# A change to a kernel

A Trainium2 kernel in Tile for eight cores. Each change is traced through the code before it is run; then its result is given, and at the end why.

## The reference

~~~python
import numpy as np
import jax
import jax.numpy as jnp
def _softmax(x, axis=-1):
    return jax.nn.softmax(x, axis=axis)
def _gelu(x):
    return jax.nn.gelu(x, approximate=True)
def _silu(x):
    return jax.nn.silu(x)
def _sigmoid(x):
    return jax.nn.sigmoid(x)
def _layernorm(x, axis=-1, eps=1e-5):
    m = jnp.mean(x, axis=axis, keepdims=True)
    v = jnp.var(x, axis=axis, keepdims=True)
    return (x - m) / jnp.sqrt(v + eps)
def _scatter_add(tgt, idx, src, axis=0):
    return tgt.at[idx].add(src)
def _segment_sum(src, seg, n):
    return jax.ops.segment_sum(src, seg, n)
kernel_name = 'mk_adj_resnorm_d2_adj_512_2768ad'
def setup_float32(seed: int = 0):
    np.random.seed(seed)
    _w = jnp.asarray
    def _rec_inputs():
        import jax
        import jax.numpy as jnp
        _gk = jax.random.key(0)
        x = -0.0003929 + 0.9999 * jax.random.normal(jax.random.fold_in(_gk, 1), (128, 128, 512), jnp.float32)
        _a = jax.random.bernoulli(jax.random.fold_in(_gk, 2), 0.0625, (128, 128, 128))
        _a = jnp.logical_or(_a, jnp.swapaxes(_a, -1, -2))
        _a = jnp.logical_or(_a, jnp.eye(128, dtype=bool))
        _af = _a.astype(jnp.float32)
        _af = _af * jax.random.uniform(jax.random.fold_in(_gk, 3), (128, 128, 128), jnp.float32, 0.05, 1)
        adj = _af
        return x, adj
    x, adj = _rec_inputs()
    def _L0_gnn_setup():
        import jax, jax.numpy as jnp
        import numpy as np
        EPS = 1e-06
        key = jax.random.key(0)
        k1, k2, k3 = jax.random.split(key, 3)
        B, N, F, O = (8, 4096, 512, 512)
        x = jax.random.normal(k1, (B, N, F), dtype=jnp.float32)
        adj = jax.random.uniform(k2, (B, N, N), dtype=jnp.float32)
        W = jax.random.normal(k3, (O, 2 * F), dtype=jnp.float32) * (1.0 / np.sqrt(2 * F))
        return {'x': x, 'adj': adj, 'W': W}
    _L0_gnn_all = _L0_gnn_setup()
    _L0_gnn_in = {k: v for k, v in _L0_gnn_all.items() if k in ('W', )}
    del _L0_gnn_all
    def _L1_gnn_setup():
        import jax, jax.numpy as jnp
        import numpy as np
        B, N, F_IN, F_HID, F_OUT = (32, 1024, 512, 512, 512)
        def _gcn_layer(x, adj, W, b):
            support = jnp.einsum('bnf,fh->bnh', x, W)
            return jnp.einsum('bnm,bmh->bnh', adj, support) + b
        key = jax.random.key(0)
        ks = jax.random.split(key, 8)
        def xavier(k, fan_in, fan_out):
            bound = float(np.sqrt(6.0 / (fan_in + fan_out)))
            return jax.random.uniform(k, (fan_in, fan_out), jnp.float32, -bound, bound)
        return {'batch_graph': jax.random.normal(ks[0], (B, N, F_IN), jnp.float32), 'adj': jax.random.uniform(ks[1], (B, N, N), jnp.float32), 'W1': xavier(ks[2], F_IN, F_HID), 'b1': jnp.zeros((F_HID,), jnp.float32), 'W2': xavier(ks[3], F_HID, F_HID), 'b2': jnp.zeros((F_HID,), jnp.float32), 'W3': xavier(ks[4], F_HID, F_OUT), 'b3': jnp.zeros((F_OUT,), jnp.float32)}
    _L1_gnn_all = _L1_gnn_setup()
    _L1_gnn_in = {k: v for k, v in _L1_gnn_all.items() if k in ('W1', 'b1', 'W2', 'b2', 'W3', 'b3', )}
    del _L1_gnn_all
    return {
        "x": x,
        "adj": adj,
        "L0_gnn_W": _L0_gnn_in["W"],
        "L1_gnn_W1": _L1_gnn_in["W1"],
        "L1_gnn_b1": _L1_gnn_in["b1"],
        "L1_gnn_W2": _L1_gnn_in["W2"],
        "L1_gnn_b2": _L1_gnn_in["b2"],
        "L1_gnn_W3": _L1_gnn_in["W3"],
        "L1_gnn_b3": _L1_gnn_in["b3"],
    }
def reference_float32(x, adj, L0_gnn_W, L1_gnn_W1, L1_gnn_b1, L1_gnn_W2, L1_gnn_b2, L1_gnn_W3, L1_gnn_b3):
    import jax
    import jax.numpy as jnp
    def _L0_gnn_ref(x, adj, W):
        import jax, jax.numpy as jnp
        import numpy as np
        EPS = 1e-06
        deg = jnp.sum(adj, axis=-1, keepdims=True)
        agg = jnp.einsum('bij,bjf->bif', adj, x) / jnp.maximum(deg, EPS)
        cat = jnp.concatenate([x, agg], axis=2)
        out = jnp.einsum('bnf,of->bno', cat, W)
        return jax.nn.relu(out)
    def _L1_gnn_ref(batch_graph, adj, W1, b1, W2, b2, W3, b3):
        import jax, jax.numpy as jnp
        import numpy as np
        B, N, F_IN, F_HID, F_OUT = (32, 1024, 512, 512, 512)
        def _gcn_layer(x, adj, W, b):
            support = jnp.einsum('bnf,fh->bnh', x, W)
            return jnp.einsum('bnm,bmh->bnh', adj, support) + b
        x = jax.nn.relu(_gcn_layer(batch_graph, adj, W1, b1))
        x = jax.nn.relu(_gcn_layer(x, adj, W2, b2))
        out = _gcn_layer(x, adj, W3, b3)
        return out
    x = _layernorm(x + _L0_gnn_ref(x, adj, L0_gnn_W), axis=-1)
    x = _layernorm(x + _L1_gnn_ref(x, adj, L1_gnn_W1, L1_gnn_b1, L1_gnn_W2, L1_gnn_b2, L1_gnn_W3, L1_gnn_b3), axis=-1)
    return x
def setup_inputs():
    return {k: jnp.asarray(v).astype(jnp.bfloat16) for k, v in setup_float32(0).items()}
def reference(**inputs):
    out = reference_float32(**{k: v.astype(jnp.float32) for k, v in inputs.items()})
    return jax.tree.map(lambda v: v.astype(jnp.bfloat16), out)
~~~

## The kernel

This version passes the check below.

~~~python
import concourse.bass as bass
import concourse.tile as tile
from contextlib import ExitStack
from concourse import mybir
from concourse.masks import make_identity
from concourse.replica_groups import get_cc_xor_peer_info
BF = mybir.dt.bfloat16
F32 = mybir.dt.float32
ACTF = mybir.ActivationFunctionType
ALU = mybir.AluOpType
ET = mybir.EngineType
NB, N, F, KB = 16, 128, 512, 4
LAST, TAIL = 11, 1
def input_shard_spec():
    return {
        "x": (("core_a", "core_b", "hbm"), None, None),
        "adj": (("core_a", "core_b", "hbm"), None, None),
    }
class Plan:
    LAT = {("P", "A"): 210, ("P", "D"): 210, ("A", "P"): 180, ("D", "P"): 180, ("A", "D"): 190, ("D", "A"): 230,
           ("D", "D"): 130, ("A", "A"): 130, ("P", "P"): 0, ("D", "G"): 250, ("G", "D"): 250}
    BIAS = 250
    SLACK = {"P": 40, "A": 100, "D": 100, "G": 100}
    def __init__(self):
        self.tasks = []
    def add(self, prio, engines, emit, deps=(), bank=0, frees=0, at=0):
        prio = (self.base(prio[0]) + prio[1],) + tuple(prio[2:])
        t = dict(id=len(self.tasks), prio=prio, engines=engines, emit=emit, deps=[d for d in deps if d is not None],
                 bank=bank, frees=frees, at=at, done=None, eng=None)
        self.tasks.append(t)
        return t
    @staticmethod
    def base(b):
        return 10 * min(b, LAST) + TAIL * max(0, b - LAST)
    def run(self, banks=8):
        free = {"P": 0.0, "A": 0.0, "D": 0.0, "G": 0.0}
        avail = [0.0] * banks
        todo = list(self.tasks)
        order = []
        while todo:
            best = None
            for t in todo:
                if any(d["done"] is None for d in t["deps"]):
                    continue
                if t["bank"] and not avail:
                    continue
                cand = None
                for e, dur in t["engines"].items():
                    s = max(free[e], t["at"])
                    for d in t["deps"]:
                        s = max(s, d["done"] + self.LAT.get((d["eng"], e), 150))
                    if t["bank"]:
                        s = max(s, min(avail))
                    key = (s + dur + (self.BIAS if e == "D" and len(t["engines"]) > 1 else 0), s, e, dur)
                    if cand is None or key < cand:
                        cand = key
                if cand is None:
                    continue
                _, s, e, dur = cand
                key = (max(s, free[e] + self.SLACK[e]), t["prio"], s)
                if best is None or key < best[0]:
                    best = (key, t, e, s, dur)
            assert best is not None, "no task can start"
            _, t, e, s, dur = best
            if t["bank"]:
                avail.remove(min(avail))
            t["done"], t["eng"], t["start"] = s + dur, e, s
            free[e] = s + dur
            if t["frees"]:
                avail.append(s + dur + 180)
            todo.remove(t)
            order.append(t)
        self.end = max(t["done"] for t in order)
        order.sort(key=lambda t: (t["start"], t["id"]))
        return order
def kernel(tc, ins, outs):
    nc = tc.nc
    x, adj, w0 = ins["x"], ins["adj"], ins["L0_gnn_W"]
    ws = [ins["L1_gnn_W%d" % i] for i in (1, 2, 3)]
    bs = [ins["L1_gnn_b%d" % i] for i in (1, 2, 3)]
    out = outs[0]
    with ExitStack() as es:
        const = es.enter_context(tc.sbuf_pool(name="const", bufs=1))
        work = es.enter_context(tc.sbuf_pool(name="work", bufs=3))
        small = es.enter_context(tc.sbuf_pool(name="small", bufs=6))
        psum = es.enter_context(tc.psum_pool(name="psum", bufs=8))
        x_sb = const.tile([N, NB, F], BF, name="x_sb")
        w0_sb = [[work.tile([N, F], BF, name="w0_sb", tag="h", bufs=4), work.tile([N, F], BF, name="w0_sb", tag="h3" if ob < 3 else "s3")] for ob in range(4)]
        w_sb = [const.tile([N, KB, F], BF, name="w%d_sb" % i) for i in (1, 2, 3)]
        b_sb = const.tile([N, 2, KB], BF, name="b_sb")
        b_f = const.tile([N, 2, KB], F32, name="b_f")
        b3_row = const.tile([N, F], BF, name="b3_row")
        ident = const.tile([N, N], BF, name="ident")
        fold = const.tile([N, 4, 32], F32, name="fold")
        eps = const.tile([N, 1], F32, name="eps")
        w0t = const.tile([N, 8, F], BF, name="w0t")
        adjT = const.tile([N, NB, N], BF, name="adjT")
        adjnT = const.tile([N, NB, N], BF, name="adjnT")
        recv = const.tile([N, 7, NB, F], BF, name="recv")
        make_identity(nc, ident[:])
        nc.vector.memset(eps[:], 1e-5)
        clock = [1900.0]
        at = {}
        aps, xps = {}, {}
        def arrive(cost, key):
            clock[0] += max(cost, 370)
            at[key] = clock[0] + 900
        def load_adj(q):
            aps[q] = work.tile([N, 4, 4, 32], BF, name="ap", tag="ap", bufs=4)
            for c in range(4):
                nc.sync.dma_start(out=aps[q][c * 32:(c + 1) * 32],
                                  in_=adj[4 * q:4 * q + 4, :, c * 32:(c + 1) * 32].rearrange("b (u n) f -> n b u f", u=4))
                arrive(224, ("ap", q))
        def load_xp(b):
            xps[b // 2] = work.tile([N, 2, 4, N], BF, name="xp", tag="xp", bufs=3)
            for i in range(4):
                nc.sync.dma_start(out=xps[b // 2][i * 32:(i + 1) * 32],
                                  in_=x[b:b + 2, :, i * N:(i + 1) * N].rearrange("b (j n) f -> n b j f", j=4))
                arrive(364, ("xp", b))
            at["xp", b + 1] = at["xp", b]
        def load_x(a, b):
            nc.sync.dma_start(out=x_sb[:, a:b, :], in_=x[a:b].rearrange("b n f -> n b f"))
            for k in range(a, b):
                arrive(395, ("x", k))
        def load_w(i):
            nc.sync.dma_start(out=w_sb[i][:], in_=ws[i].rearrange("(k p) h -> p k h", p=N))
            arrive(1580, ("w", i))
        for i in range(2):
            nc.gpsimd.dma_start(out=b_sb[:, i, :], in_=bs[i].rearrange("(k p) -> p k", p=N))
        nc.gpsimd.dma_start(out=b3_row[:], in_=bs[2][None, :].to_broadcast([N, F]))
        load_x(0, 1)
        load_adj(0)
        for half in range(2):
            for ob in range(4):
                nc.scalar.dma_start(out=w0_sb[ob][half][:], in_=w0[ob * N:(ob + 1) * N, half * F:(half + 1) * F])
                arrive(380, ("w0", half, ob))
        load_x(1, 2)
        load_xp(2)
        load_x(2, 4)
        load_w(0)
        load_adj(1)
        load_xp(4)
        load_x(4, 6)
        load_w(1)
        load_w(2)
        load_adj(2)
        load_adj(3)
        load_xp(6)
        load_x(6, 8)
        load_xp(8)
        load_x(8, 10)
        load_xp(10)
        load_x(10, 12)
        load_xp(12)
        load_x(12, 14)
        load_xp(14)
        load_x(14, 16)
        plan = Plan()
        T = {}
        def ps(dt=F32):
            return psum.tile([N, 512 if dt == F32 else 1024], dt, name="ps", tag="ps")
        def cp(eng, o, i):
            if eng == "A":
                nc.scalar.copy(out=o, in_=i)
            else:
                nc.vector.tensor_copy(out=o, in_=i)
        CP = {"A": 478, "D": 598}
        X = mybir.AxisListType.X
        def misc(e):
            nc.vector.tensor_copy(out=b_f[:], in_=b_sb[:])
        def warm(e, n):
            scr = ps()
            for _ in range(n):
                nc.tensor.matmul(scr[:], lhsT=w0t[:, 7, :N], rhs=w0t[:, 7, :], start=True, stop=True)
        nc.vector.memset(w0t[:, 7, :], 0.0)
        t = plan.add((-1, 0), {"P": 4000}, lambda e: warm(e, 10), bank=1, frees=1, at=1000)
        T["warm2"] = plan.add((-1, 0), {"P": 1000}, lambda e: warm(e, 3), [t], bank=1, frees=1, at=5700)
        T["bias"] = plan.add((3, 0), {"D": 100}, misc, at=8000)
        def mkfold(e):
            nc.vector.reduce_sum(out=fold[:, 0, :], in_=ident[:].rearrange("p (q c) -> p c q", q=4), axis=X)
            for c in range(1, 4):
                nc.vector.tensor_copy(out=fold[:, c, :], in_=fold[:, 0, :])
        T["fold"] = plan.add((0, 0), {"D": 500}, mkfold, at=1700)
        for q in range(4):
            st = {}
            def adjt(e, q=q):
                nc.vector.transpose(out=adjT[:, 4 * q:4 * q + 4, :].rearrange("p b n -> p (b n)"),
                                    in_=aps[q][:].rearrange("p b u f -> p (b u f)"))
            def part(e, q=q, st=st):
                st["pd"] = small.tile([N, 16], F32, name="pd", tag="pd", bufs=2)
                nc.vector.reduce_sum(out=st["pd"][:], in_=aps[q][:].rearrange("p b u f -> p (b u) f"), axis=X)
            def degp(e, st=st):
                st["p"] = ps()
                nc.tensor.matmul(st["p"][:, :16], lhsT=fold[:].rearrange("p a b -> p (a b)"), rhs=st["pd"][:], start=True, stop=True)
            def clampd(e, st=st):
                st["rp"] = small.tile([N, 16], F32, name="rp", tag="rp", bufs=2)
                nc.vector.tensor_scalar(out=st["rp"][:], in0=st["p"][:, :16], scalar1=1e-6, scalar2=None, op0=ALU.max)
            def recd(e, st=st):
                nc.vector.reciprocal(st["rp"][:], st["rp"][:])
            def scale(e, q=q, st=st):
                st["apn"] = work.tile([N, 16, 32], BF, name="apn", tag="apn", bufs=1)
                eng = nc.gpsimd if e == "G" else nc.vector
                eng.tensor_tensor(out=st["apn"][:], in0=aps[q][:].rearrange("p b u f -> p (b u) f"),
                                  in1=st["rp"][:, :, None].to_broadcast([N, 16, 32]), op=ALU.mult)
            def adjnt(e, q=q, st=st):
                nc.vector.transpose(out=adjnT[:, 4 * q:4 * q + 4, :].rearrange("p b n -> p (b n)"),
                                    in_=st["apn"][:].rearrange("p u f -> p (u f)"))
            pr = (q, -1)
            t = plan.add(pr, {"D": 602}, part, at=at["ap", q])
            t = plan.add(pr, {"P": 300}, degp, [t, T["fold"]], bank=1)
            t = plan.add(pr, {"D": 80}, clampd, [t], frees=1)
            t = plan.add(pr, {"D": 80}, recd, [t])
            t = plan.add(pr, {"G": 1105} if q else {"D": 602}, scale, [t])
            T["adjnT", q] = plan.add(pr, {"D": 602}, adjnt, [t])
            T["adjT", q] = plan.add((2 * q, 2), {"D": 602}, adjt, at=at["ap", q])
        T["w0t"] = {}
        w0p = {}
        def permute(o, i, e):
            cp(e, o.rearrange("p (c i f) -> p c i f", c=4, i=4), i.rearrange("p (i c f) -> p c i f", i=4, c=4))
        for ob in range(4):
            def perm(e, ob=ob):
                w0p[ob] = work.tile([N, F], BF, name="w0p", tag="x1b", bufs=4)
                permute(w0p[ob][:], w0_sb[ob][0][:], e)
            T["w0p", ob] = plan.add((0, 1, -1), {"D": 263, "A": 530}, perm, at=at["w0", 0, ob])
        for k2 in range(4):
            st = {}
            def pw(e, k2=k2, st=st):
                st["p"] = ps(BF)
                for kk in range(2):
                    k = k2 * 2 + kk
                    for ob in range(4):
                        src = (w0p[ob] if k < 4 else w0_sb[ob][1])[:, k % 4 * N:(k % 4 + 1) * N]
                        nc.tensor.transpose(st["p"][:, kk * 512 + ob * N: kk * 512 + (ob + 1) * N], src, ident[:])
            pt = plan.add((0, 1, k2), {"P": 600}, pw, [T["w0p", ob] for ob in range(4)] if k2 < 2 else [], bank=1, at=at["w0", k2 // 2, 3])
            def ew(e, k2=k2, st=st):
                cp(e, w0t[:, 2 * k2:2 * k2 + 2, :].rearrange("p a b -> p (a b)"), st["p"][:])
            T["w0t"][k2] = plan.add((0, 1, k2), {"A": 900, "D": 1130}, ew, [pt], frees=1)
        def layernorm(b, stage, h, dst, deps, st, halves=1):
            def stats(e):
                st["st"] = small.tile([N, 6], F32, name="st", tag="st%d" % stage)
                nc.vector.bn_stats(out=st["st"][:], in_=h()[:])
            def aggr(e):
                st["mv"] = small.tile([N, 2], F32, name="mv", tag="mv%d" % stage)
                nc.vector.bn_aggr(out=st["mv"][:], in_=st["st"][:])
            def sq(e):
                st["rs"] = small.tile([N, 2], F32, name="rs", tag="rs%d" % stage)
                nc.scalar.activation(out=st["rs"][:, 0:1], in_=st["mv"][:, 1:2], func=ACTF.Sqrt, bias=eps[:])
            def rec(e):
                nc.vector.reciprocal(st["rs"][:, 0:1], st["rs"][:, 0:1])
            def shift(e):
                nc.vector.scalar_tensor_tensor(out=st["rs"][:, 1:2], in0=st["mv"][:, 0:1], scalar=-1.0, in1=st["rs"][:, 0:1],
                                               op0=ALU.mult, op1=ALU.mult)
            def norm(e, c):
                w = F // halves
                if e == "A":
                    nc.scalar.activation(out=dst(c), in_=h()[:, c * w:(c + 1) * w], func=ACTF.Identity,
                                         bias=st["rs"][:, 1:2], scale=st["rs"][:, 0:1])
                else:
                    nc.vector.tensor_scalar(out=dst(c), in0=h()[:, c * w:(c + 1) * w], scalar1=st["mv"][:, 0:1],
                                            scalar2=st["rs"][:, 0:1], op0=ALU.subtract, op1=ALU.mult)
            t = plan.add((b, stage, 0), {"D": 602}, stats, deps)
            t = plan.add((b, stage, 1), {"D": 75}, aggr, [t])
            t = plan.add((b, stage, 2), {"A": 95}, sq, [t])
            t = plan.add((b, stage, 3), {"D": 81}, rec, [t])
            t2 = plan.add((b, stage, 4), {"D": 75}, shift, [t])
            for c in range(halves):
                tn = plan.add((b, stage, 5), {"D": 322, "A": 530} if halves == 1 else {"DA"[c]: 330}, lambda e, c=c: norm(e, c), [t2])
            return tn
        SPLIT = {NB - 1: 2}
        for b in range(NB):
            st = {}
            q = b // 4
            def dep(name, back):
                return T.get((name, b - back))
            def xt(e, b=b, st=st):
                st["xT"] = work.tile([N, KB, N], BF, name="xT", tag="xT", bufs=4)
                nc.vector.transpose(out=st["xT"][:].rearrange("p c (j n) -> p c j n", j=4),
                                    in_=xps[b // 2][:, b % 2].rearrange("p j (c f) -> p c j f", c=4))
            def xperm(e, b=b, st=st):
                st["xq"] = work.tile([N, F], BF, name="xq", tag="aT")
                permute(st["xq"][:], x_sb[:, b, :], e)
            def pxt(e, b=b, st=st):
                st["px"] = ps(BF)
                for fb in range(KB):
                    nc.tensor.transpose(st["px"][:, fb * N:(fb + 1) * N], st["xq"][:, fb * N:(fb + 1) * N], ident[:])
            def ext(e, st=st):
                st["xT"] = work.tile([N, KB, N], BF, name="xT", tag="xT", bufs=4)
                cp(e, st["xT"][:].rearrange("p k n -> p (k n)"), st["px"][:, :F])
            if b < 2:
                txt = plan.add((b, 0), {"D": 263, "A": 530}, xperm, at=at["x", b])
                txt = plan.add((b, 0), {"P": 270}, pxt, [txt], bank=1)
                txt = plan.add((b, 0), CP, ext, [txt], frees=1)
            else:
                txt = plan.add((b, 0), {"D": 602}, xt, [dep("l0", 4)], at=at["xp", b])
            def pcat(e, b=b, st=st):
                st["pc"] = ps()
                for fb in range(KB):
                    nc.tensor.matmul(st["pc"][:, fb * N:(fb + 1) * N], lhsT=x_sb[:, b, fb * N:(fb + 1) * N],
                                     rhs=adjnT[:, b, :], start=True, stop=True)
            pt = plan.add((b, 1), {"P": 262}, pcat, [T["adjnT", q]], bank=1, at=at["x", b])
            def ecat_(e, st=st):
                st["ag"] = work.tile([N, KB, N], BF, name="ag", tag="ag")
                cp(e, st["ag"][:].rearrange("p a c -> p (a c)"), st["pc"][:])
            ecat = plan.add((b, 1), CP, ecat_, [pt, dep("l0", 3)], frees=1)
            def pl0a(e, st=st):
                st["pl"] = ps()
                for fb in range(KB):
                    nc.tensor.matmul(st["pl"][:], lhsT=st["xT"][:, fb, :], rhs=w0t[:, fb, :], start=(fb == 0), stop=False)
            def pl0b(e, st=st):
                for fb in range(KB):
                    nc.tensor.matmul(st["pl"][:], lhsT=st["ag"][:, fb, :], rhs=w0t[:, 4 + fb, :], start=False, stop=(fb == 3))
            tl = plan.add((b, 2), {"P": 1052}, pl0a, [txt, T["w0t"][0], T["w0t"][1]], bank=1)
            T["l0", b] = plan.add((b, 2), {"P": 1052}, pl0b, [ecat, tl, T["w0t"][2], T["w0t"][3]])
            def h0(e, b=b, st=st):
                st["h"] = work.tile([N, F], BF, name="h", tag="h", bufs=4)
                nc.vector.scalar_tensor_tensor(out=st["h"][:], in0=st["pl"][:], scalar=0.0, in1=x_sb[:, b, :], op0=ALU.max, op1=ALU.add)
            T["h0", b] = plan.add((b, 2), {"D": 602}, h0, [T["l0", b], dep("n0", 4)], frees=1)
            def x1dst(c, st=st):
                st["x1"] = work.tile([N, F], BF, name="x1", tag="x1")
                return st["x1"][:]
            T["n0", b] = layernorm(b, 3, lambda st=st: st["h"], x1dst, [T["h0", b], dep("a1", 3)], st)
            def x1b(e, st=st):
                st["x1b"] = work.tile([N, F], BF, name="x1b", tag="x1b", bufs=4)
                nc.vector.tensor_tensor(out=st["x1b"][:], in0=st["x1"][:], in1=b3_row[:], op=ALU.add)
            tx1b = plan.add((b + 1, 3), {"D": 335}, x1b, [T["n0", b], dep("h3", 4)], at=8000)
            T["x1b", b] = tx1b
            def pa1(e, b=b, st=st):
                st["pa"] = ps()
                for fb in range(KB):
                    nc.tensor.matmul(st["pa"][:, fb * N:(fb + 1) * N], lhsT=st["x1"][:, fb * N:(fb + 1) * N], rhs=adjT[:, b, :],
                                     start=True, stop=True)
            T["a1", b] = plan.add((b, 4), {"P": 264}, pa1, [T["n0", b], T["adjT", q]], bank=1)
            def ea1(e, st=st):
                st["aT"] = work.tile([N, KB, N], BF, name="aT", tag="aT")
                cp(e, st["aT"][:].rearrange("p k n -> p (k n)"), st["pa"][:])
            ta = plan.add((b, 4), CP, ea1, [T["a1", b], dep("h1", 3)], frees=1)
            def ph1(e, st=st):
                st["ph"] = ps()
                for hb in range(KB):
                    for fb in range(KB):
                        nc.tensor.matmul(st["ph"][:, hb * N:(hb + 1) * N], lhsT=w_sb[0][:, fb, hb * N:(hb + 1) * N], rhs=st["aT"][:, fb, :],
                                         start=(fb == 0), stop=(fb == 3))
            T["h1", b] = plan.add((b, 5), {"P": 1056}, ph1, [ta], bank=1, at=at["w", 0])
            def relu(e, key, layer, src, st=st):
                st[key] = work.tile([N, KB, N], BF, name=key, tag=key)
                for hb in range(KB):
                    if e == "A":
                        nc.scalar.activation(out=st[key][:, hb, :], in_=st[src][:, hb * N:(hb + 1) * N], func=ACTF.Relu,
                                             bias=b_f[:, layer, hb:hb + 1])
                    else:
                        nc.vector.tensor_scalar(out=st[key][:, hb, :], in0=st[src][:, hb * N:(hb + 1) * N],
                                                scalar1=b_f[:, layer, hb:hb + 1], scalar2=0.0, op0=ALU.add, op1=ALU.max)
            RELU = {"A": 640, "D": 1040}
            th = plan.add((b, 5), RELU, lambda e, r=relu: r(e, "hT", 0, "ph"), [T["h1", b], T["bias"], dep("s2", 3)], frees=1)
            def ps2(e, st=st):
                st["p2"] = ps()
                for fb in range(KB):
                    nc.tensor.matmul(st["p2"][:], lhsT=st["hT"][:, fb, :], rhs=w_sb[1][:, fb, :], start=(fb == 0), stop=(fb == 3))
            T["s2", b] = plan.add((b, 6), {"P": 1052}, ps2, [th], bank=1, at=at["w", 1])
            def es2(e, st=st):
                st["s2"] = work.tile([N, F], BF, name="s2", tag="s2")
                cp(e, st["s2"][:], st["p2"][:])
            t2 = plan.add((b, 6), CP, es2, [T["s2", b], dep("h2", 3)], frees=1)
            def ph2(e, b=b, st=st):
                st["pg"] = ps()
                for hb in range(KB):
                    nc.tensor.matmul(st["pg"][:, hb * N:(hb + 1) * N], lhsT=st["s2"][:, hb * N:(hb + 1) * N], rhs=adjT[:, b, :],
                                     start=True, stop=True)
            T["h2", b] = plan.add((b, 7), {"P": 264}, ph2, [t2], bank=1)
            tg = plan.add((b, 7), RELU, lambda e, r=relu: r(e, "h2T", 1, "pg"), [T["h2", b], dep("s3", 3)], frees=1)
            def ps3(e, st=st):
                st["p3"] = ps()
                for fb in range(KB):
                    nc.tensor.matmul(st["p3"][:], lhsT=st["h2T"][:, fb, :], rhs=w_sb[2][:, fb, :], start=(fb == 0), stop=(fb == 3))
            T["s3", b] = plan.add((b, 8), {"P": 1052}, ps3, [tg], bank=1, at=at["w", 2])
            def es3(e, st=st):
                st["s3"] = work.tile([N, F], BF, name="s3", tag="s3")
                cp(e, st["s3"][:], st["p3"][:])
            t3 = plan.add((b, 8), CP, es3, [T["s3", b], dep("z3", 3)], frees=1)
            def pz3(e, b=b, st=st):
                if b < NB - 1:
                    st["pz"] = ps()
                nc.tensor.matmul(st["pz"][:], lhsT=adjT[:, b, :], rhs=st["s3"][:], start=(b < NB - 1), stop=True)
            if b == NB - 1:
                def px1b(e, st=st):
                    st["pz"] = ps()
                    nc.tensor.matmul(st["pz"][:], lhsT=ident[:], rhs=st["x1b"][:], start=True, stop=False)
                tp = plan.add((b, 8), {"P": 263}, px1b, [tx1b, T["s3", b]], bank=1)
                T["z3", b] = plan.add((b, 9), {"P": 263}, pz3, [t3, tp])
                layernorm(b, 10, lambda st=st: st["pz"], lambda c, b=b, w=F // 2: x_sb[:, b, c * w:(c + 1) * w],
                          [T["z3", b]], {}, 2)
                continue
            T["z3", b] = plan.add((b, 9), {"P": 263}, pz3, [t3], bank=1)
            def h3(e, st=st):
                st["h3"] = work.tile([N, F], BF, name="h3", tag="h3")
                nc.vector.tensor_tensor(out=st["h3"][:], in0=st["pz"][:], in1=st["x1b"][:], op=ALU.add)
            T["h3", b] = plan.add((b, 9), {"D": 602}, h3, [T["z3", b], tx1b, dep("n3", 3)], frees=1)
            st3 = {}
            T["n3", b] = layernorm(b, 10, lambda st=st: st["h3"], lambda c, b=b: x_sb[:, b, :], [T["h3", b]], st3)
        order = plan.run()
        with tc.manual_schedule(engines={ET.PE, ET.Activation, ET.DVE}):
            for t in order:
                t["emit"](t["eng"])
        ov = out.rearrange("(r b) n f -> r b n f", r=8)
        total = sum(bin(get_cc_xor_peer_info(r, r).peer_dma_mask).count("1") for r in range(1, 8))
        pieces = [(b, slice(c * F // SPLIT.get(b, 1), (c + 1) * F // SPLIT.get(b, 1))) for b in range(NB) for c in range(SPLIT.get(b, 1))]
        with tc.collective(replica_groups=[list(range(8))], shared_outs=[recv[:]], sems=len(pieces)) as cc:
            for arm in tc.SwitchCoreId([ET.Pool, ET.SP], n=128):
                rank = arm.logical % 8
                if rank:
                    info = get_cc_xor_peer_info(arm.logical, rank)
                    for k, (b, cols) in enumerate(pieces):
                        cc.remote_dma(recv[:, rank - 1, b, cols], x_sb[:, b, cols], remote_sem=cc.sems[k],
                                      pid=info.peer_pid, routing_id=info.peer_routing_id, dma_engine_mask=info.peer_dma_mask)
                else:
                    cc.wait_entry_barrier(synchronizes=[])
                    for k, (b, cols) in enumerate(pieces):
                        nc.sync.dma_start(out=ov[0, b, :, cols], in_=x_sb[:, b, cols])
                        cc.wait_inc(cc.sems[k], total, acquire=[recv[:, :, b, cols]])
                        nc.sync.dma_start(out=ov[1:8, b, :, cols].rearrange("r n f -> n r f"), in_=recv[:, :, b, cols])
~~~

## The check

Each version is built for the chip and then run in the instruction-level simulator with its race detector on. The run must end, and the outputs must be finite and agree with the reference within bounds. A version can fail by a data race, a semaphore race, a deadlock, NaN or inf, wrong values, a read of memory that it has not written, or a refusal by the build. The simulator fills memory that was never written with NaN and refuses most reads of bytes that still belong to an earlier tile. Tile gives a tile its slot at its first write; tiles of one tag take their slots in the order in which the code first writes them, while other ready work may be reordered; a deadlock over slots is found when the kernel is built.

## Change 1, to the kernel above

~~~diff
--- before.py
+++ after.py
@@ -10,7 +10,7 @@
 ALU = mybir.AluOpType
 ET = mybir.EngineType
 NB, N, F, KB = 16, 128, 512, 4
-LAST, TAIL = 11, 1
+LAST, TAIL = 11, 2
 def input_shard_spec():
     return {
         "x": (("core_a", "core_b", "hbm"), None, None),
@@ -23,10 +23,10 @@
     SLACK = {"P": 40, "A": 100, "D": 100, "G": 100}
     def __init__(self):
         self.tasks = []
-    def add(self, prio, engines, emit, deps=(), bank=0, frees=0, at=0):
+    def add(self, prio, engines, emit, deps=(), bank=0, frees=0, at=0, tag=None):
         prio = (self.base(prio[0]) + prio[1],) + tuple(prio[2:])
         t = dict(id=len(self.tasks), prio=prio, engines=engines, emit=emit, deps=[d for d in deps if d is not None],
-                 bank=bank, frees=frees, at=at, done=None, eng=None)
+                 bank=bank, frees=frees, at=at, tag=tag, done=None, eng=None)
         self.tasks.append(t)
         return t
     @staticmethod
@@ -85,7 +85,7 @@
         small = es.enter_context(tc.sbuf_pool(name="small", bufs=6))
         psum = es.enter_context(tc.psum_pool(name="psum", bufs=8))
         x_sb = const.tile([N, NB, F], BF, name="x_sb")
-        w0_sb = [[work.tile([N, F], BF, name="w0_sb", tag="h", bufs=4), work.tile([N, F], BF, name="w0_sb", tag="h3" if ob < 3 else "s3")] for ob in range(4)]
+        w0_sb = x_sb[:, NB - 8:NB, :].rearrange("p (h o) f -> p h o f", h=2)
         w_sb = [const.tile([N, KB, F], BF, name="w%d_sb" % i) for i in (1, 2, 3)]
         b_sb = const.tile([N, 2, KB], BF, name="b_sb")
         b_f = const.tile([N, 2, KB], F32, name="b_f")
@@ -99,18 +99,31 @@
         recv = const.tile([N, 7, NB, F], BF, name="recv")
         make_identity(nc, ident[:])
         nc.vector.memset(eps[:], 1e-5)
-        clock = [1900.0]
+        clock = [80.0, 0.0]
         at = {}
         aps, xps = {}, {}
-        def arrive(cost, key):
-            clock[0] += max(cost, 370)
-            at[key] = clock[0] + 900
-        def load_adj(q):
-            aps[q] = work.tile([N, 4, 4, 32], BF, name="ap", tag="ap", bufs=4)
-            for c in range(4):
+        def arrive(cost, *keys):
+            clock[0] += 365
+            clock[1] = max(clock[1], clock[0] + 650) + cost
+            for key in keys:
+                at[key] = clock[1] + 1040
+        def load_adj(q, pieces=range(4)):
+            if q not in aps:
+                aps[q] = work.tile([N, 4, 4, 32], BF, name="ap", tag="ap", bufs=4)
+            for c in pieces:
                 nc.sync.dma_start(out=aps[q][c * 32:(c + 1) * 32],
                                   in_=adj[4 * q:4 * q + 4, :, c * 32:(c + 1) * 32].rearrange("b (u n) f -> n b u f", u=4))
                 arrive(224, ("ap", q))
+        def load_w0(half, k):
+            nc.sync.dma_start(out=w0_sb[:, half, 2 * k:2 * k + 2, :],
+                              in_=w0[2 * k * N:2 * (k + 1) * N, half * F:(half + 1) * F].rearrange("(o p) f -> p o f", p=N))
+            arrive(728, ("w0", half, 2 * k), ("w0", half, 2 * k + 1))
+        def load_bias():
+            for i in range(2):
+                nc.sync.dma_start(out=b_sb[:, i, :], in_=bs[i].rearrange("(k p) -> p k", p=N))
+                arrive(224, "bias")
+            nc.sync.dma_start(out=b3_row[:], in_=bs[2][None, :].to_broadcast([N, F]))
+            arrive(364, "b3")
         def load_xp(b):
             xps[b // 2] = work.tile([N, 2, 4, N], BF, name="xp", tag="xp", bufs=3)
             for i in range(4):
@@ -120,24 +133,22 @@
             at["xp", b + 1] = at["xp", b]
         def load_x(a, b):
             nc.sync.dma_start(out=x_sb[:, a:b, :], in_=x[a:b].rearrange("b n f -> n b f"))
-            for k in range(a, b):
-                arrive(395, ("x", k))
+            arrive(380 * (b - a), *(("x", k) for k in range(a, b)))
         def load_w(i):
             nc.sync.dma_start(out=w_sb[i][:], in_=ws[i].rearrange("(k p) h -> p k h", p=N))
             arrive(1580, ("w", i))
-        for i in range(2):
-            nc.gpsimd.dma_start(out=b_sb[:, i, :], in_=bs[i].rearrange("(k p) -> p k", p=N))
-        nc.gpsimd.dma_start(out=b3_row[:], in_=bs[2][None, :].to_broadcast([N, F]))
+        load_adj(0, (0, 1))
+        load_w0(0, 0)
+        load_adj(0, (2, 3))
         load_x(0, 1)
-        load_adj(0)
-        for half in range(2):
-            for ob in range(4):
-                nc.scalar.dma_start(out=w0_sb[ob][half][:], in_=w0[ob * N:(ob + 1) * N, half * F:(half + 1) * F])
-                arrive(380, ("w0", half, ob))
+        load_w0(0, 1)
+        load_w0(1, 0)
+        load_w0(1, 1)
         load_x(1, 2)
         load_xp(2)
         load_x(2, 4)
         load_w(0)
+        load_bias()
         load_adj(1)
         load_xp(4)
         load_x(4, 6)
@@ -174,8 +185,8 @@
                 nc.tensor.matmul(scr[:], lhsT=w0t[:, 7, :N], rhs=w0t[:, 7, :], start=True, stop=True)
         nc.vector.memset(w0t[:, 7, :], 0.0)
         t = plan.add((-1, 0), {"P": 4000}, lambda e: warm(e, 10), bank=1, frees=1, at=1000)
-        T["warm2"] = plan.add((-1, 0), {"P": 1000}, lambda e: warm(e, 3), [t], bank=1, frees=1, at=5700)
-        T["bias"] = plan.add((3, 0), {"D": 100}, misc, at=8000)
+        T["warm2"] = plan.add((-1, 0), {"P": 800}, lambda e: warm(e, 3), [t], bank=1, frees=1, at=5300)
+        T["bias"] = plan.add((3, 0), {"D": 100}, misc, at=at["bias"])
         def mkfold(e):
             nc.vector.reduce_sum(out=fold[:, 0, :], in_=ident[:].rearrange("p (q c) -> p c q", q=4), axis=X)
             for c in range(1, 4):
@@ -220,7 +231,7 @@
         for ob in range(4):
             def perm(e, ob=ob):
                 w0p[ob] = work.tile([N, F], BF, name="w0p", tag="x1b", bufs=4)
-                permute(w0p[ob][:], w0_sb[ob][0][:], e)
+                permute(w0p[ob][:], w0_sb[:, 0, ob, :], e)
             T["w0p", ob] = plan.add((0, 1, -1), {"D": 263, "A": 530}, perm, at=at["w0", 0, ob])
         for k2 in range(4):
             st = {}
@@ -229,7 +240,7 @@
                 for kk in range(2):
                     k = k2 * 2 + kk
                     for ob in range(4):
-                        src = (w0p[ob] if k < 4 else w0_sb[ob][1])[:, k % 4 * N:(k % 4 + 1) * N]
+                        src = (w0p[ob][:] if k < 4 else w0_sb[:, 1, ob, :])[:, k % 4 * N:(k % 4 + 1) * N]
                         nc.tensor.transpose(st["p"][:, kk * 512 + ob * N: kk * 512 + (ob + 1) * N], src, ident[:])
             pt = plan.add((0, 1, k2), {"P": 600}, pw, [T["w0p", ob] for ob in range(4)] if k2 < 2 else [], bank=1, at=at["w0", k2 // 2, 3])
             def ew(e, k2=k2, st=st):
@@ -264,7 +275,8 @@
             t = plan.add((b, stage, 3), {"D": 81}, rec, [t])
             t2 = plan.add((b, stage, 4), {"D": 75}, shift, [t])
             for c in range(halves):
-                tn = plan.add((b, stage, 5), {"D": 322, "A": 530} if halves == 1 else {"DA"[c]: 330}, lambda e, c=c: norm(e, c), [t2])
+                tn = plan.add((b, stage, 5), {"D": 322, "A": 530} if halves == 1 else {"DA"[c]: 330}, lambda e, c=c: norm(e, c), [t2],
+                              tag=b if stage == 10 else None)
             return tn
         SPLIT = {NB - 1: 2}
         for b in range(NB):
@@ -322,7 +334,7 @@
             def x1b(e, st=st):
                 st["x1b"] = work.tile([N, F], BF, name="x1b", tag="x1b", bufs=4)
                 nc.vector.tensor_tensor(out=st["x1b"][:], in0=st["x1"][:], in1=b3_row[:], op=ALU.add)
-            tx1b = plan.add((b + 1, 3), {"D": 335}, x1b, [T["n0", b], dep("h3", 4)], at=8000)
+            tx1b = plan.add((b + 1, 3), {"D": 335}, x1b, [T["n0", b], dep("h3", 4)], at=at["b3"])
             T["x1b", b] = tx1b
             def pa1(e, b=b, st=st):
                 st["pa"] = ps()
~~~

### Trace

1. The hunks in order.
 - `TAIL` goes from 1 to 2: priorities of batches above 11.
 - `add` takes `tag`, stored in the dict.
 - `w0_sb` stops being eight work tiles (tags h, h3, s3) and becomes a view of `x_sb[:, 8:16, :]`, shape [128, 2, 4, 512].
 - `clock` and `arrive` get a new time model with several keys.
 - `load_adj` takes pieces. `load_w0` and `load_bias` are new and issue on the sync queue.
 - `load_x` makes one `arrive` call.
 - The load sequence is reordered: adj pieces, w0 in four DMAs, bias after `load_w(0)`.
 - `warm2`, `bias` and `x1b` get new start times.
 - `perm` and `pw` read the new view.
 - The last norm task carries a tag.

2. `TAIL` and `tag`. `base(b)` is 110 + 2*(b-11) above 11, so batch 15 gives 118. `run` reads `prio` only as a sort key, and dependencies still gate each task. Nothing in `run` reads `tag`. Could a new order put a consumer before its producer in the emitted code? A task starts only after every dep's `done`, and the final sort is by start, so producers with nonzero durations stay first. This closes for data order.

3. Keys of `at`. `load_bias` sets `at["bias"]` and `at["b3"]`; both are read after all loads have run. `arrive(380 * (b - a), *(("x", k) ...))` sets each ("x", k). `load_w0(half, k)` sets ("w0", half, 2k) and ("w0", half, 2k+1); with k = 0 and 1 this gives 0..3, so `at["w0", k2 // 2, 3]` exists. `load_adj(0, (0, 1))` creates `aps[0]`, and the second call reuses it, so all four 32-partition pieces are written. Closed.

4. Shapes of the w0 loads. The out is `w0_sb[:, half, 2k:2k+2, :]`, [128, 2, 512]. The source is 256 rows by 512 columns rearranged to p, o, f, also [128, 2, 512]. The columns run to 1024, the width of W. The view splits 8 slabs of one tile as h=2, o=4 on free dims only, with partitions still in dim 0. Slab map: half 0, ob 0..3 is `x_sb` 8..11; half 1, ob 0..3 is `x_sb` 12..15. Legal.

5. Bias loads moved to sync. They are plain bf16 copies, legal on the hardware queue. `misc` reads `b_sb` and `x1b` reads `b3_row`, both traced later, so each read depends on its load. Closed.

6. Tags of the removed tiles. h (4), h3 and s3 (3 each) lose early users, so pressure only falls. `w0p` still takes the four x1b slots. `x1b` of batch 0 follows `n0`, which follows `l0`, which needs all four `w0t` parts and so `pw`, the last reader of `w0p`. That closes slot reuse there. SBUF use does not grow.

7. Who owns `x_sb` slabs 8..15 when W is read? The trace order of writes is:
 - `load_w0(0, 0)`, `load_w0(0, 1)`, `load_w0(1, 0)`, `load_w0(1, 1)` write slabs 8..15 with W.
 - Later in the same straight run of calls, unchanged, `load_x(8, 10)`, `load_x(10, 12)`, `load_x(12, 14)`, `load_x(14, 16)` write slabs 8..15 with x.
 - Only then does `plan = Plan()` come, and the readers of `w0_sb` are traced by `t["emit"](t["eng"])` inside the `manual_schedule` block.
 
 So is there any reader of W traced between the two sets of writes? `perm` is a closure whose body runs at emit time, and so is `pw`. The loads are called immediately. There is none.

8. What the dependency tracking makes of this. Dependencies follow the traced access history. `load_x(8, 10)` has a write-after-write on the two half-0 `load_w0` DMAs' slabs. `permute(w0p[ob][:], w0_sb[:, 0, ob, :], e)` for ob=0 is a read after the most recent write of slab 8, which is `load_x(8, 10)`. It therefore waits for x[8] and copies x[8]. ob=1 gives x[9], ob=2 x[10], ob=3 x[11]. In `pw` with k=4..7, `w0_sb[:, 1, ob, :]` gives x[12..15]. Could the priorities let `perm` run early at `at["w0", 0, ob]`? That number only steers `Plan`, and no semaphore comes from it. The read stays ordered after x. This suspicion stands: W never reaches `w0t`.

9. Is that order a race instead? The overwrite of W is ordered by write-after-write and the read by read-after-write, both on overlapping bytes of one tile. Nothing is unordered, so no race and no NaN: all bytes are written and finite.

10. Could it be a deadlock? `xp` has 3 slots; batches 2, 4 and 6 fill them. `load_xp(8)` needs the slot of xp 2, released after `xt` of batches 2 and 3 on the Vector engine, which the fixed plan puts after the `perm` tasks. If `load_x(8, 10)` had to stay behind `load_xp(8)` on the sync queue, `perm` would wait for `load_x(8, 10)`, that for `load_xp(8)`, and that for `xt`, a cycle. The sync queue is not in `engines={ET.PE, ET.Activation, ET.DVE}`, so its order is not fixed. `load_x(8, 10)` takes no slot and depends only on the w0 loads. Being ready, it may pass the load that lacks a slot; the same holds for 10..15. Then `perm` proceeds, `xt` runs and the xp slots free. The cycle exists only if the build keeps the sync order strict, and that is a residual risk.

11. Size of the error. W has standard deviation 1/32, while x is near 1. `w0t` built from x gives `pl` about 32 times larger with unrelated weights. `h0` adds relu of that to x, and the layer norm then normalises a different vector. All 16 batches on all cores use `w0t`, so the output differs throughout, while `eps` and the variance keep it finite.

12. The rest. Output stores and remote copies read `x_sb` after the final norms, whose last write to each slab is traced after every read of x, so they stay ordered. The PSUM tiles and `cc.sems` are untouched.

13. Weighing. The aliasing fault is certain under traced order: the x loads of slabs 8..15 precede every read of W. Whether it shows as wrong values or as a stall depends on the sync queue's order. Ready loads may be moved ahead of a slot-blocked one, which makes finite wrong values the likelier first failure and a deadlock the second.

Verdict before the run: it gives wrong values (chance of passing: 4 in 100).

### Result

The version gave wrong values.

~~~text
AssertionError: relative error 5.851571e-01 > 2e-2
assert 0.5851570919643795 < 0.02
~~~

## Trying a fix

Steps 7 and 8 found it: relative error 5.851571e-01 against 2e-2 comes from `perm` and `pw` copying x[8..15] instead of W. The four late `load_x` DMAs must be traced after the last `pw`, before any reader of x in slabs 8..15.

~~~diff
--- before.py
+++ after.py
@@ -132,6 +132,12 @@
                 arrive(364, ("xp", b))
             at["xp", b + 1] = at["xp", b]
+        late, packed = [], []
         def load_x(a, b):
-            nc.sync.dma_start(out=x_sb[:, a:b, :], in_=x[a:b].rearrange("b n f -> n b f"))
+            def issue():
+                nc.sync.dma_start(out=x_sb[:, a:b, :], in_=x[a:b].rearrange("b n f -> n b f"))
+            if a >= NB - 8:
+                late.append(issue)
+            else:
+                issue()
             arrive(380 * (b - a), *(("x", k) for k in range(a, b)))
         def load_w(i):
@@ -243,4 +249,8 @@
                         src = (w0p[ob][:] if k < 4 else w0_sb[:, 1, ob, :])[:, k % 4 * N:(k % 4 + 1) * N]
                         nc.tensor.transpose(st["p"][:, kk * 512 + ob * N: kk * 512 + (ob + 1) * N], src, ident[:])
+                packed.append(k2)
+                if len(packed) == 4:
+                    for issue in late:
+                        issue()
             pt = plan.add((0, 1, k2), {"P": 600}, pw, [T["w0p", ob] for ob in range(4)] if k2 < 2 else [], bank=1, at=at["w0", k2 // 2, 3])
             def ew(e, k2=k2, st=st):
@@ -310,5 +320,5 @@
                     nc.tensor.matmul(st["pc"][:, fb * N:(fb + 1) * N], lhsT=x_sb[:, b, fb * N:(fb + 1) * N],
                                      rhs=adjnT[:, b, :], start=True, stop=True)
-            pt = plan.add((b, 1), {"P": 262}, pcat, [T["adjnT", q]], bank=1, at=at["x", b])
+            pt = plan.add((b, 1), {"P": 262}, pcat, [T["adjnT", q]] + (list(T["w0t"].values()) if b >= NB - 8 else []), bank=1, at=at["x", b])
             def ecat_(e, st=st):
                 st["ag"] = work.tile([N, KB, N], BF, name="ag", tag="ag")
~~~

The fourth `pw` is traced after every `perm`, so W's readers see W and the four deferred loads wait for them. The added `w0t` dependencies keep `pcat` of batches 8 to 15 behind those loads; `h0` already follows `w0t` through `l0`. No tile is added. The new risk is sync DMAs traced inside `manual_schedule` after the slot-blocked `load_xp` calls; the sync engine is not in its fixed set, so a stall is unlikely. Chance of passing: 86 in 100.

The patched version passed the check.

The pass confirms that W reaches `w0t` once the four loads are traced after the last `pw`; the patched version was not run on a chip. It cures the fault and keeps the change. The loads of x[8..15] give up starting before W's readers finish, and `at["x", b]` still models their old place in the sequence. Whether `pcat` needed its added dependencies is not proven, since no run tested that hunk alone.

## Why change 1 failed

Dependencies follow traced order, not planned time: a closure reads whatever the last write traced before its `t["emit"](t["eng"])` left. The rule comes from Tile's access history. Before the change W had work tiles of its own, which no `load_x` wrote, so early x loads were harmless. A chip would compute the same wrong values, since the program itself orders x before the reads; not run.

The trace in hindsight. The forecast before the first run was right, by the real cause. Steps 7 and 8 decided it. The result settles the doubt of step 10: the build found no slot cycle, so the `xp` loads waiting for slots did not block the x loads that `perm` needs. The check states that other ready work may be reordered; that these loads would pass was open until then. The patched version leaves the `load_xp` calls where they were, traces the late x loads after them, and built too.

Step 8 has one false detail: it gives `load_x(8, 10)` a write-after-write on "the two half-0 `load_w0` DMAs' slabs". `load_x(8, 10)` writes slabs 8 and 9, which of the W loads only `load_w0(0, 0)` wrote; `load_w0(0, 1)` wrote slabs 10 and 11, which `load_x(10, 12)` overwrites. The conclusion of the step does not change.

To carry over. When a staging buffer is folded into a view of a tile that is loaded later, compare the traced position of that later load with the traced position of the deferred closures that read the staged data, not with their planned start times.
